# A change to a kernel

A Trainium2 kernel in raw Bass. Each change is traced through the code before it is run; then its result is given, and at the end why.

## The inputs

From the reference program:

~~~python
kernel_name = 'mk_seq_preln_d1_jaxref_r8_008e20'
~~~

The reference program's inputs, by name, type and shape:

~~~text
L0_attn_x: float32 [32, 256, 128]
L0_attn_W_in: float32 [512, 128]
L0_attn_conv_w: float32 [256, 1, 4]
L0_attn_conv_b: float32 [256]
L0_attn_W_gate: float32 [96, 256]
L0_attn_W_delta: float32 [256, 64]
L0_attn_delta_bias: float32 [256]
L0_attn_A_log: float32 [256, 16]
L0_attn_D: float32 [256]
L0_attn_W_out: float32 [128, 256]
L0_ffn_gate_w: float32 [8, 128]
L0_ffn_w_gate: float32 [8, 128, 176]
L0_ffn_w_up: float32 [8, 128, 176]
L0_ffn_w_down: float32 [8, 176, 128]
L0_ffn_sw_gate: float32 [128, 352]
L0_ffn_sw_up: float32 [128, 352]
L0_ffn_sw_down: float32 [352, 128]
~~~

## The kernel

This version passes the check below. Parts that the changes do not touch are left out, as marked.

~~~python
from contextlib import ExitStack
import concourse.bass as bass
from concourse import mybir
ALU = mybir.AluOpType
ACT = mybir.ActivationFunctionType
AX = mybir.AxisListType
F32 = mybir.dt.float32
F32R = mybir.dt.float32r
P = 128
SEQS, T, DIM = 32, 256, 128
HIDDEN, STATES, RANK, TAPS = 256, 16, 64, 4
HALVES = HIDDEN // P
TILES = T // P
GS = 4
CB = P // GS
JB = P // CB
# ... lines 17 to 19 left out
EXPERTS, WIDTH, SHARED = 8, 176, 352
ROUTED = EXPERTS * WIDTH
FEATURES = ROUTED + SHARED
RCHUNKS = ROUTED // P
CHUNKS = -(-FEATURES // P)
LAST = FEATURES - (CHUNKS - 1) * P
ORDER = list(range(RCHUNKS, CHUNKS)) + list(range(RCHUNKS))
NSH = CHUNKS - RCHUNKS
COMBS = -(-RCHUNKS // 2)
PARTS = 2
PRODUCTS = ((0, 0), (1, 0), (0, 1))
EPS = 1e-5
# ... lines 32 to 38 stand in the diff
def comb_chunks(i):
    return list(range(2 * i, min(2 * i + 2, RCHUNKS)))
def build(nc, x, W_in, conv_w, conv_b, W_gate, W_delta, delta_bias, A_log, Dskip, W_out,
          gate_w, w_gate, w_up, w_down, sw_gate, sw_up, sw_down, out):
    with ExitStack() as ctx:
        def sb(name, shape, dt=F32):
            return ctx.enter_context(nc.sbuf_tensor(name, shape, dt))
        def sem(name):
            return ctx.enter_context(nc.semaphore(name))
        features = sb("features", [P, CHUNKS, T])
        state = sb("state", [P, RS, JB, T])
        read = sb("read", [P, RR, JB, T])
        rep = [sb(f"rep{i}", [P, HALVES * JB, 2, T]) for i in range(2)]
# ... lines 52 to 69 left out
        eps = sb("eps", [P, 1])
# ... lines 71 to 75 left out
        router = sb("router", [DIM, EXPERTS])
# ... lines 77 to 79 left out
        ident = sb("ident", [P, P])
        sum_sel = sb("sum_sel", [P, CB])
        before = sb("before", [P, EXPERTS, EXPERTS])
# ... lines 83 to 86 left out
        mean_var = sb("mean_var", [P, 2 * TILES, 2])
        neg_mean = sb("neg_mean", [P, 2 * TILES])
        log_var = sb("log_var", [P, 2 * TILES])
        rstd = sb("rstd", [P, 2 * TILES])
        shift = sb("shift", [P, 2 * TILES])
# ... lines 92 to 94 left out
        gate = [sb(f"gate{i}", [P, HALVES, T]) for i in range(2)]
        g_sb = sb("g_sb", [GATES, T])
        z_e = sb("z_e", [P, HALVES, T])
        z_relu = sb("z_relu", [P, HALVES, T])
        dd = sb("dd", [P, HALVES, 2, T])
# ... lines 100 to 102 left out
        x1 = [sb(f"x1_{i}", [P, TILES, DIM]) for i in range(2)]
        xn2 = sb("xn2", [P, TILES, DIM])
        xn2T_parts = [[sb(f"xn2T{b}_part{i}", [DIM, T], F32R) for i in range(PARTS)] for b in range(2)]
        logit = sb("logit", [P, TILES, EXPERTS])
        ahead = sb("ahead", [P, TILES * EXPERTS, 2, EXPERTS])
        top = sb("top", [P, TILES])
        shifted = sb("shifted", [P, TILES, EXPERTS])
        expd = sb("expd", [P, TILES, EXPERTS])
        total = sb("total", [P, TILES])
        picked = sb("picked", [P, TILES, EXPERTS])
        denom = sb("denom", [P, TILES])
        comb_parts = sb("comb_parts", [P, TILES, LOW + EXPERTS], F32R)
        combT = sb("combT", [LOW + EXPERTS, T], F32R)
        g_silu = [sb(f"g_silu{i}", [P, T]) for i in range(3)]
        result = [sb(f"result{i}", [P, TILES, DIM]) for i in range(2)]
        decay_ps = ctx.enter_context(nc.psum_tensor("decay_ps", [P, 2, JB, T], F32))
        banks = [ctx.enter_context(nc.psum_tensor(f"work{i}_ps", [P, 512], F32)) for i in range(3)]
# ... lines 120 to 124 left out
        xn2T_ps = banks[0][:, 0:T]
        gate_ps = banks[1]
        combT_ps = banks[1][0:LOW + EXPERTS, 0:T]
        proj_ps = banks[2][:, 0:TILES * DIM]
        z_ps = banks[2][:].rearrange("p (c t) -> p c t", c=HALVES)
        xnT_ps = banks[2][:, 0:T]
        logit_ps = banks[1][:, 0:16].rearrange("p (j e) -> p j e", j=TILES)
        rank_ps = banks[1][:, 16:32]
        picked_sum_ps = banks[1][:, 32:34]
        inv_ps = banks[1][:, 34:36]
        comb_ps = banks[1][:, 48:64].rearrange("p (j e) -> p j e", j=TILES)
        equal_ps = banks[1][:, 128:256]
# ... lines 137 to 146 left out
        weights_ready = sem("weights_ready")
        decay_zero = sem("decay_zero")
        x_loaded = [sem(f"x_loaded{i}") for i in range(RX)]
# ... lines 150 to 156 stand in the diff
        ln2_done = sem("ln2_done")
        xnT_mm = sem("xnT_mm")
        xnT_high = sem("xnT_high")
# ... lines 160 to 162 left out
        gate_mm = sem("gate_mm")
        gate_done = sem("gate_done")
        g_mm = sem("g_mm")
        g_done = sem("g_done")
# ... lines 167 to 171 left out
        z_exp_done = sem("z_exp_done")
        z_one_done = sem("z_one_done")
# ... lines 174 to 177 left out
        du_done = sem("du_done")
        dd_done = sem("dd_done")
        rep_in = [sem(f"rep_in{i}") for i in range(HALVES)]
# ... lines 181 to 185 left out
        y_taken = sem("y_taken")
        proj_mm = sem("proj_mm")
        x1_done = sem("x1_done")
        xn2T_mm = sem("xn2T_mm")
        xn2T_high = sem("xn2T_high")
# ... lines 191 to 196 stand in the diff
        comb_split = sem("comb_split")
        combT_mm = sem("combT_mm")
        combT_done = sem("combT_done")
        gu_mm = sem("gu_mm")
        silu_done = sem("silu_done")
        h_done = sem("h_done")
        cb_mm = sem("cb_mm")
        hc_done = sem("hc_done")
# ... lines 205 to 233 left out
        def count(value):
            return max(value, 0)
# ... lines 236 to 283 left out
        def _(pool):
# ... lines 285 to 309 left out
            def body(k, on):
                def inject_group(n, q):
# ... lines 312 to 315 left out
                    pool.wait_ge(state_done, count(at - RI + 1))
                    du_all = rep[n % 2][:, half * JB:(half + 1) * JB, 1, :]
                    b_all = bc[n % 2][:, 0, g, :].unsqueeze(1).broadcast_to([P, JB, T])
                    pool.tensor_tensor(inject[:, at % RI], du_all, b_all, ALU.mult).then_inc(inject_done, 1)
                def read_group(n, q):
# ... lines 321 to 324 left out
                    pool.wait_ge(sum_done, count(at - RR + 1))
                    c_all = bc[n % 2][:, 1, g, :].unsqueeze(1).broadcast_to([P, JB, T])
                    pool.tensor_tensor(read[:, at % RR], state[:, at % RS], c_all, ALU.mult).then_inc(read_done, 1)
                for q in range(GROUPS):
                    if q + 2 < GROUPS and on(0):
                        inject_group(k, q + 2)
                    if q + 2 >= GROUPS and on(1):
# ... lines 332 to 338 stand in the diff
        @block.scalar
        def _(act):
# ... lines 341 to 344 left out
            act.activation(neg_a[:], turned_a, ACT.Exp).then_inc(prep_a, 1)
            for half in range(HALVES):
                cols = slice(half * P, (half + 1) * P)
                act.copy(wo[0][:, half, :], turned_ps[:, 2, cols]).then_inc(weights_ready, 1)
                act.copy(wout[:, half, :], turned_ps[:, 2, (2 + half) * P:(3 + half) * P]).then_inc(weights_ready, 1)
                act.copy(wg[:, half, :], turned_ps[:, 3, half * P:half * P + GATES]).then_inc(weights_ready, 1)
                act.copy(wdelta[:, half, :],
                         turned_ps[0:RANK, 3, (2 + half) * P:(3 + half) * P]).then_inc(weights_ready, 1)
            act.wait_ge(weights_ready, WEIGHT_STEPS)
            def body(k, on):
                f = k - 2
                def silu(m):
                    r, at = rows(ORDER[m]), CHUNKS * f + m
                    act.wait_ge(gu_mm, at + 1)
                    act.wait_ge(h_done, count(at - 2))
                    act.activation(g_silu[m % 3][0:r, :], banks[BANK[m]][0:r, 0:T], ACT.Silu).then_inc(silu_done, 1)
                def decays(n, q):
                    half, g = divmod(q, SG)
                    at = GROUPS * n + q
                    act.wait_ge(rep_in[half], 16 * JB * (n + 1))
                    act.wait_ge(state_done, count(at - 1))
                    for j in range(JB):
                        col = (g * HALVES + half) * JB + j
                        last = act.activation(decay_ps[:, at % 2, j, 1:T], rep[n % 2][:, half * JB + j, 0, 1:T], ACT.Exp,
                                              scale=neg_a[:, col:col + 1])
                    last.then_inc(decay_done, 1)
                if on(1) or on(-2):
                    act.preload_act_table_set("silu_and_others")
                if on(1):
                    n = k + 1
                    act.wait_ge(conv_mm, n + 1)
                    act.wait_ge(sum_done, count(GROUPS * (n - 2) + SG + 1))
                    for half in range(HALVES):
                        last = act.activation(u[n % 2][:, half, :], conv_ps[:, half * T:(half + 1) * T], ACT.Silu,
                                              bias=conv_bias[:, half:half + 1])
# ... lines 380 to 388 stand in the diff
                    act.wait_ge(bc_out, 16 * n)
                    act.wait_ge(z_mm, n)
                    act.copy(g_sb[:], g_ps).then_inc(g_done, 1)
                if on(-2):
                    silu(1)
                    silu(2)
                    silu(3)
                    silu(4)
                if on(1) and not on(0):
# ... lines 398 to 404 stand in the diff
                    n = k + 1
                    act.wait_ge(z_mm, n + 1)
                    act.wait_ge(delta_done, n)
                    for half in range(HALVES):
                        last = act.activation(z_e[:, half, :], z_ps[:, half, :], ACT.Abs, bias=delta_b[:, half:half + 1])
                    last.then_inc(z_abs_done, 1)
                    for half in range(HALVES):
# ... lines 412 to 447 stand in the diff
                    act.wait_ge(xnT_mm, n)
                    for j in range(TILES):
                        last = act.activation(xn[:, j, :], x_in[n % RX][:, j, :], ACT.Identity, scale=rstd[:, j:j + 1],
                                              bias=shift[:, j:j + 1])
# ... lines 452 to 495 stand in the diff
            steps(body)
        @block.vector
        def _(dve):
            for part in xnT_parts:
                dve.memset(part[:, 0:TAPS - 1].bitcast(F32), 0.0).then_inc(prep, 1)
            dve.memset(comb_parts[:].bitcast(F32), 0.0).then_inc(prep, 1)
            dve.memset(mean_var[:], 1.0).then_inc(prep, 1)
            dve.memset(eps[:], EPS).then_inc(prep, 1)
            dve.wait_ge(w_loaded, 16 * len(setup_loads))
            for half in range(HALVES):
                for tap in range(TAPS):
                    dve.tensor_scalar(wconv_rows[:, half, tap, :], win_rows[:, half, :],
                                      taps[:, half, tap:tap + 1], None, ALU.mult).then_inc(prep, 1)
# ... lines 509 to 532 left out
            def body(k, on):
                f = k - 2
                def scan(q):
                    at = GROUPS * k + q
                    dve.wait_ge(decay_done, at + 1)
                    dve.wait_ge(inject_done, at + 1)
                    dve.wait_ge(read_done, count(at - RS + 1))
                    dve.tensor_tensor_scan(state[:, at % RS].rearrange("p j t -> p (j t)"),
                                           decay_ps[:, at % 2].rearrange("p j t -> p (j t)"),
                                           inject[:, at % RI].rearrange("p j t -> p (j t)"), 0.0,
                                           ALU.mult, ALU.add).then_inc(state_done, 1)
                def gated_up(m):
                    r, at = rows(ORDER[m]), CHUNKS * f + m
                    dve.wait_ge(silu_done, at + 1)
                    dve.wait_ge(down_mm, count(at - CHUNKS + 1))
                    dve.tensor_tensor(features[0:r, ORDER[m], :], g_silu[m % 3][0:r, :], banks[BANK[m]][0:r, T:2 * T],
                                      ALU.mult).then_inc(h_done, 1)
                def weigh(i):
                    chunks = comb_chunks(i)
                    to = features[:, chunks[0]:chunks[-1] + 1, :].rearrange("p c t -> p (c t)")
                    dve.wait_ge(cb_mm, COMBS * f + i + 1)
                    dve.wait_ge(h_done, CHUNKS * f + NSH + chunks[-1] + 1)
                    dve.tensor_tensor(to, to, banks[COMB_BANK[i]][:, 0:len(chunks) * T], ALU.mult).then_inc(hc_done, 1)
                def take_y(n, half):
                    dve.wait_ge(sum_done, GROUPS * n + SG * (half + 1))
                    dve.wait_ge(proj_mm, n)
                    dve.wait_ge(gate_done, n + 1)
                    dve.tensor_tensor(y_gated[:, half, :], y_ps, gate[n % 2][:, half, :], ALU.mult).then_inc(y_taken, 1)
# ... lines 561 to 569 stand in the diff
                    dve.wait_ge(stored[n % 2], 16 * (n // 2))
                    dve.tensor_tensor(result[n % 2][:].rearrange("p j d -> p (j d)"), down_ps,
                                      x1[n % 2][:].rearrange("p j d -> p (j d)"), ALU.add).then_inc(result_done, 1)
                if on(2):
                    n = k + 2
                    dve.wait_ge(x_loaded[n % RX], 16 * (n // RX + 1))
                    for j in range(TILES):
                        last = dve.bn_stats(stats1[:, j, :], x_in[n % RX][:, j, :])
                    last.then_inc(stats_done, 1)
                if on(-2):
                    gated_up(1)
# ... lines 581 to 587 stand in the diff
                    gated_up(2)
                if on(0):
                    scan(1)
                if on(-2):
                    gated_up(3)
                if on(-1):
                    n = k - 1
                    dve.wait_ge(proj_mm, n + 1)
                    dve.tensor_tensor(x1[n % 2][:].rearrange("p j d -> p (j d)"), proj_ps,
                                      x_in[n % RX][:].rearrange("p j d -> p (j d)"), ALU.add).then_inc(x1_done, 1)
                if on(-2):
                    gated_up(4)
                if on(-1):
                    n = k - 1
                    dve.wait_ge(x1_done, n + 1)
                    for j in range(TILES):
# ... lines 604 to 610 stand in the diff
                    dve.wait_ge(ffn_high, PARTS)
                    dve.tensor_tensor(ffn_gate[1][:], gate_staged, ffn_gate[0][:].bitcast(F32),
                                      ALU.subtract).then_inc(ffn_ready, 1)
                    dve.tensor_tensor(ffn_up[1][:], up_staged, ffn_up[0][:].bitcast(F32),
                                      ALU.subtract).then_inc(ffn_ready, 1)
                if on(0):
                    scan(2)
                if on(1):
                    n = k + 1
# ... lines 620 to 625 stand in the diff
                    n = k + 1
                    dve.wait_ge(z_log_done, n + 1)
                    dve.wait_ge(z_lost_done, n + 1)
                    dve.tensor_tensor(z_ps, z_ps, z_e[:], ALU.subtract).then_inc(z_sum_done, 1)
                    dve.wait_ge(z_sum_done, n + 1)
                    dve.tensor_tensor(z_ps, z_ps, z_relu[:], ALU.add).then_inc(delta_done, 1)
                    dve.wait_ge(delta_done, n + 1)
# ... lines 633 to 643 stand in the diff
                if on(-2):
                    gated_up(5)
                    gated_up(6)
                    gated_up(7)
                if on(0):
                    scan(5)
                if on(-2):
                    for m in range(8, CHUNKS):
                        gated_up(m)
# ... lines 653 to 695 stand in the diff
                    n = k + 2
                    dve.wait_ge(xnT_high, n + 1)
                    dve.tensor_tensor(xnT_parts[1][:, TAPS - 1:], xnT_ps, xnT_parts[0][:, TAPS - 1:].bitcast(F32),
# ... lines 699 to 727 stand in the diff
            pe.wait_ge(w_loaded, 16 * len(setup_loads))
            pe.wait_ge(consts, 5)
            pe.wait_ge(prep, PARTS + 3 + HALVES * TAPS)
            for half in range(HALVES):
                cols = slice(half * P, (half + 1) * P)
                for tap in range(TAPS):
                    pe.transpose(turned_ps[:, half, tap * P:(tap + 1) * P], wconv_rows[:, half, tap, :], ident[:])
                pe.transpose(turned_ps[:, 2, cols], win_rows[:, HALVES + half, :], ident[:])
                pe.transpose(turned_ps[:, 2, (2 + half) * P:(3 + half) * P], wout_rows[:, cols], ident[:])
                pe.transpose(turned_ps[:, 3, half * P:half * P + GATES], wgate_rows[:, cols],
                             ident[0:GATES, 0:GATES])
                pe.transpose(turned_ps[0:RANK, 3, (2 + half) * P:(3 + half) * P], wdelta_rows[:, half, :], ident[:])
            pe.transpose(banks[0][:, 0:EXPERTS], router_rows, ident[0:EXPERTS, 0:EXPERTS])
            pe.transpose(turned_vectors, vector_rows, ident[0:3 * HALVES, 0:3 * HALVES])
            arows = HALVES * JB * SG
            pe.transpose(turned_a, a_log_rows, ident[0:arows, 0:arows]).then_inc(turned, 1)
            pe.wait_ge(weights_ready, WEIGHT_STEPS)
            def body(k, on):
                f = k - 2
                def sum_states(n, q):
                    half, g = divmod(q, SG)
                    at = GROUPS * n + q
                    if g == 0:
                        pe.matmul(y_ps, skip[:, half, :], u[n % 2][:, half, :], start=True, stop=False,
                                  skip_group_check=True)
                    pe.wait_ge(read_done, at + 1)
                    for j in range(JB):
                        last = pe.matmul(y_ps[j * CB:(j + 1) * CB, :], sum_sel[:], read[:, at % RR, j, :],
                                         start=False, stop=(g == SG - 1), skip_group_check=True)
                    last.then_inc(sum_done, 1)
                def gate_up(m, n):
                    chunk, r, bank = ORDER[m], rows(ORDER[m]), banks[BANK[m]]
                    for side, weights in enumerate((ffn_gate, ffn_up)):
                        for w, d in PRODUCTS:
                            last = pe.matmul(bank[0:r, side * T:(side + 1) * T],
                                             weights[w][:, chunk * P:chunk * P + r], xn2T_parts[n % 2][d][:],
                                             start=(w + d == 0), stop=(d == 1))
                    last.then_inc(gu_mm, 1)
                def taken(m):
                    return CHUNKS * f + m + 1
                def spread_comb(i):
                    pe.wait_ge(combT_done, f + 1)
                    for at, chunk in enumerate(comb_chunks(i)):
                        last = pe.matmul(banks[COMB_BANK[i]][:, at * T:(at + 1) * T], csel[:, chunk * P:(chunk + 1) * P],
                                         combT[:], start=True, stop=True)
                    last.then_inc(cb_mm, 1)
                def down(m):
                    chunk, r = ORDER[m], rows(ORDER[m])
                    if chunk < RCHUNKS:
                        pe.wait_ge(hc_done, COMBS * f + chunk // 2 + 1)
                    else:
                        pe.wait_ge(h_done, taken(m))
                    fresh = m == 0 and not on(0)
                    for j in range(TILES):
                        last = pe.matmul(down_ps[:, j * DIM:(j + 1) * DIM], features[0:r, chunk, j * P:(j + 1) * P],
                                         ffn_down[0:r, chunk, :], start=fresh and j == 0, stop=(m == CHUNKS - 1),
                                         skip_group_check=True)
                    last.then_inc(down_mm, 1)
                if on(1):
                    n = k + 1
                    pe.wait_ge(u_done, n + 1)
                    for half in range(HALVES):
                        last = pe.matmul(g_ps, wg[:, half, :], u[n % 2][:, half, :], start=(half == 0),
# ... lines 791 to 811 stand in the diff
                if on(-1):
                    n = k - 1
                    if on(-2):
                        pe.wait_ge(h_done, taken(2))
                    pe.wait_ge(y_taken, HALVES * (n + 1))
                    for j in range(TILES):
                        for half in range(HALVES):
                            last = pe.matmul(proj_ps[:, j * DIM:(j + 1) * DIM], y_gated[:, half, j * P:(j + 1) * P],
                                             wout[:, half, :], start=(half == 0), stop=(half == HALVES - 1))
                    last.then_inc(proj_mm, 1)
                if on(0):
                    pe.wait_ge(y_taken, HALVES * k)
                    pe.wait_ge(result_done, count(k - 2))
                    sum_states(k, 0)
                if on(1):
                    n = k + 1
                    pe.wait_ge(g_done, n + 1)
                    if on(-1):
                        pe.wait_ge(x1_done, k)
                    for half in range(HALVES):
                        last = pe.matmul(z_ps[:, half, :], wdelta[:, half, :], g_sb[0:RANK, :], start=True, stop=True)
# ... lines 833 to 859 stand in the diff
                    if on(1):
                        pe.wait_ge(dd_done, k + 2)
                    elif on(-1):
                        pe.wait_ge(x1_done, k)
                    else:
                        pe.wait_ge(h_done, taken(2))
                    gate_up(7, f)
                    for m, freed in ((8, 5), (9, 6), (10, 7), (11, 8), (12, 9), (13, 10)):
                        pe.wait_ge(h_done, taken(freed))
                        gate_up(m, f)
                if on(1):
                    n = k + 1
                    if on(-2):
                        pe.wait_ge(h_done, taken(11))
                    else:
                        pe.wait_ge(gate_done, n)
                    for half in range(HALVES):
                        for w, d in PRODUCTS:
                            last = pe.matmul(gate_ps[:, half * T:(half + 1) * T], wo[w][:, half, :],
                                             xnT_parts[d][:, TAPS - 1:], start=(w + d == 0), stop=(d == 1))
                    last.then_inc(gate_mm, 1)
                if on(0):
                    pe.wait_ge(y_taken, HALVES * k + 1)
                    sum_states(k, 4)
                if on(-2):
                    pe.wait_ge(h_done, taken(12))
                    spread_comb(0)
                    pe.wait_ge(h_done, taken(13))
                    spread_comb(1)
                    if not on(0):
                        pe.wait_ge(y_taken, HALVES * SEQS)
                        pe.wait_ge(result_done, f)
# ... lines 892 to 909 stand in the diff
                    pe.wait_ge(hc_done, COMBS * f + 1)
                    spread_comb(2)
                    pe.wait_ge(hc_done, COMBS * f + 2)
                    spread_comb(3)
                    for m in range(3, 7):
                        down(m)
                    pe.wait_ge(hc_done, COMBS * f + 3)
                    spread_comb(4)
                    pe.wait_ge(hc_done, COMBS * f + 4)
# ... lines 919 to 929 stand in the diff
                        pe.wait_ge(hc_done, COMBS * (f + 1))
                    elif on(1):
                        pe.wait_ge(dd_done, k + 2)
                    pe.wait_ge(ln1_done, n + 1)
# ... lines 934 to 942 stand in the diff
                    pe.wait_ge(xnT_high, n + 1)
                    for half in range(HALVES):
                        for w, d in PRODUCTS:
                            if d == 1:
                                pe.wait_ge(xnT_low, n + 1)
                            for tap in range(TAPS):
                                last = pe.matmul(conv_ps[:, half * T:(half + 1) * T], wconv[w][:, half, tap, :],
                                                 xnT_parts[d][:, tap:tap + T], start=(w + d + tap == 0),
# ... lines 951 to 962 stand in the diff
        'L0_ffn_w_up', 'L0_ffn_w_down', 'L0_ffn_sw_gate', 'L0_ffn_sw_up', 'L0_ffn_sw_down']
def kernel(**inputs):
# ... lines 965 to 978 left out
~~~

## The check

Each version is built for the chip and then run in the instruction-level simulator with its race detector on. The run must end, and the outputs must be finite and agree with the reference within bounds. A version can fail by a data race, a semaphore race, a deadlock, NaN or inf, wrong values, a read of memory that it has not written, or a refusal by the build. The simulator fills memory that was never written with NaN and refuses most reads of bytes that still belong to an earlier tile.

## Change 1, to the kernel above

~~~diff
--- before.py
+++ after.py
@@ -32,7 +32,7 @@
 SCALE = 2.5
 LOW = 32
 RX, RI, RS, RR = 5, 4, 3, 3
-BANK = [2, 1, 2, 0, 1, 1, 0, 2, 1, 0, 2, 1, 0, 2]
+BANK = [2, 0, 2, 1, 0, 1, 0, 2, 1, 0, 2, 1, 0, 2]
 COMB_BANK = [0, 2, 0, 2, 0, 2]
 def rows(chunk):
     return P if chunk < CHUNKS - 1 else LAST
@@ -150,7 +150,7 @@
         stats_done = sem("stats_done")
         ln1_var = sem("ln1_var")
         ln2_var = sem("ln2_var")
-        ln_log = sem("ln_log")
+        ln_small = sem("ln_small")
         ln_rstd = sem("ln_rstd")
         ln_shift = sem("ln_shift")
         ln1_done = sem("ln1_done")
@@ -191,6 +191,8 @@
         xn2T_low = sem("xn2T_low")
         logit_mm = sem("logit_mm")
         rank_steps = sem("rank_steps")
+        tied_done = sem("tied_done")
+        rank_done = sem("rank_done")
         shifted_done = sem("shifted_done")
         expd_done = sem("expd_done")
         comb_steps = sem("comb_steps")
@@ -332,7 +334,7 @@
                         inject_group(k + 1, q + 2 - GROUPS)
                     if on(0):
                         read_group(k, q)
-                    if q == 1 and (on(2) or on(-1)):
+                    if q == 5 and (on(2) or on(-1)):
                         pool.wait_ge(ln_rstd, k + 3)
                         pool.tensor_tensor(shift[:], neg_mean[:], rstd[:], ALU.mult).then_inc(ln_shift, 1)
             steps(body)
@@ -380,9 +382,6 @@
                     last.then_inc(u_done, 1)
                 if on(-2):
                     silu(0)
-                    act.wait_ge(combT_mm, f + 1)
-                    act.wait_ge(cb_mm, COMBS * f)
-                    act.copy(combT[:], combT_ps).then_inc(combT_done, 1)
                 if on(1):
                     n = k + 1
                     act.wait_ge(g_mm, n + 1)
@@ -398,7 +397,11 @@
                     act.wait_ge(ffn_loaded, 16 * len(ffn_loads))
                     act.copy(ffn_gate[0][:], gate_staged).then_inc(ffn_high, 1)
                     act.copy(ffn_up[0][:], up_staged).then_inc(ffn_high, 1)
-                act.preload_act_table_set("natural_log_exp_and_others")
+                if on(1) or on(0) or on(-2):
+                    act.preload_act_table_set("exp_and_others")
+                if on(-2):
+                    act.wait_ge(shifted_done, f + 1)
+                    act.activation(expd[:], shifted[:], ACT.Exp).then_inc(expd_done, 1)
                 if on(0):
                     decays(k, 2)
                 if on(1):
@@ -412,36 +415,58 @@
                         act.activation(z_relu[:, half, :], z_ps[:, half, :], ACT.Relu, bias=delta_b[:, half:half + 1])
                     act.wait_ge(z_abs_done, n + 1)
                     act.activation(z_e[:], z_e[:], ACT.Exp, scale=-1.0).then_inc(z_exp_done, 1)
+                    act.wait_ge(z_exp_done, n + 1)
+                    act.activation(z_ps, z_e[:], ACT.Identity, bias=1.0).then_inc(z_one_done, 1)
+                if on(0):
+                    decays(k, 3)
+                if on(-2):
+                    act.wait_ge(combT_mm, f + 1)
+                    act.wait_ge(cb_mm, COMBS * f)
+                    act.copy(combT[:], combT_ps).then_inc(combT_done, 1)
+                if on(0):
+                    decays(k, 4)
                 if on(2) or on(-1):
+                    act.preload_act_table_set("natural_log")
                     act.wait_ge(ln_shift, k + 2)
                     if on(2):
                         act.wait_ge(ln1_var, TILES * (k + 3))
                     if on(-1):
                         act.wait_ge(ln2_var, TILES * k)
-                    act.activation(log_var[:], mean_var[:, :, 1], ACT.Ln, bias=eps[:, 0:1]).then_inc(ln_log, 1)
-                    act.activation(neg_mean[:], mean_var[:, :, 0], ACT.Copy, scale=-1.0)
-                if on(1):
-                    n = k + 1
-                    act.wait_ge(z_exp_done, n + 1)
-                    act.activation(z_ps, z_e[:], ACT.Identity, bias=1.0).then_inc(z_one_done, 1)
-                if on(2) or on(-1):
-                    act.wait_ge(ln_log, k + 3)
-                    act.activation(rstd[:], log_var[:], ACT.Exp, scale=-0.5).then_inc(ln_rstd, 1)
-                if on(0):
-                    decays(k, 3)
+                    act.activation(log_var[:], mean_var[:, :, 1], ACT.Ln, bias=eps[:, 0:1]).then_inc(ln_small, 1)
+                    act.activation(neg_mean[:], mean_var[:, :, 0], ACT.Copy, scale=-1.0).then_inc(ln_small, 1)
                 if on(1):
                     n = k + 1
                     act.wait_ge(z_lost_done, n + 1)
                     act.activation(z_ps, z_ps, ACT.Ln).then_inc(z_log_done, 1)
-                if on(-1):
-                    n = k - 1
-                    act.wait_ge(ln_shift, k + 3)
-                    act.wait_ge(xn2T_mm, n)
-                    for j in range(TILES):
-                        last = act.activation(xn2[:, j, :], x1[n % 2][:, j, :], ACT.Identity,
-                                              scale=rstd[:, TILES + j:TILES + j + 1],
-                                              bias=shift[:, TILES + j:TILES + j + 1])
-                    last.then_inc(ln2_done, 1)
+                if on(1) or on(-2):
+                    act.preload_act_table_set("silu_and_others")
+                if on(-2):
+                    silu(5)
+                    silu(6)
+                if on(1):
+                    n = k + 1
+                    act.wait_ge(du_done, n + 1)
+                    for half in range(HALVES):
+                        act.wait_ge(rep_in[half], 16 * JB * n)
+                    act.copy(dd[:, :, 0, :], z_ps).then_inc(dd_done, 1)
+                if on(-2):
+                    for m in range(7, CHUNKS):
+                        silu(m)
+                if on(1):
+                    n = k + 1
+                    act.wait_ge(gate_mm, n + 1)
+                    act.wait_ge(y_taken, count(HALVES * (n - 1)))
+                    act.activation(gate[n % 2][:].rearrange("p c t -> p (c t)"), gate_ps[:],
+                                   ACT.Silu).then_inc(gate_done, 1)
+                if on(2) or on(-1):
+                    act.preload_act_table_set("exp_and_others")
+                if on(0):
+                    decays(k, 5)
+                if on(2) or on(-1):
+                    act.wait_ge(ln_small, 2 * (k + 3))
+                    act.activation(rstd[:], log_var[:], ACT.Exp, scale=-0.5).then_inc(ln_rstd, 1)
+                if on(0):
+                    decays(k, 6)
                 if on(2):
                     n = k + 2
                     act.wait_ge(ln_shift, k + 3)
@@ -452,44 +477,25 @@
                     last.then_inc(ln1_done, 1)
                 if on(-1):
                     n = k - 1
-                    act.wait_ge(xn2T_mm, n + 1)
-                    act.wait_ge(gu_mm, count(CHUNKS * (n - 1)))
-                    act.copy(xn2T_parts[n % 2][0][:], xn2T_ps).then_inc(xn2T_high, 1)
-                if on(0):
-                    decays(k, 4)
-                if on(1):
-                    n = k + 1
-                    act.wait_ge(du_done, n + 1)
-                    for half in range(HALVES):
-                        act.wait_ge(rep_in[half], 16 * JB * n)
-                    act.copy(dd[:, :, 0, :], z_ps).then_inc(dd_done, 1)
-                if on(0):
-                    decays(k, 5)
-                if on(1) or on(-2):
-                    act.preload_act_table_set("silu_and_others")
-                if on(-2):
-                    for m in range(5, CHUNKS):
-                        silu(m)
-                if on(1):
-                    n = k + 1
-                    act.wait_ge(gate_mm, n + 1)
-                    act.wait_ge(y_taken, count(HALVES * (n - 1)))
-                    act.activation(gate[n % 2][:].rearrange("p c t -> p (c t)"), gate_ps[:],
-                                   ACT.Silu).then_inc(gate_done, 1)
-                act.preload_act_table_set("natural_log_exp_and_others")
-                if on(0):
-                    decays(k, 6)
+                    act.wait_ge(ln_shift, k + 3)
+                    act.wait_ge(xn2T_mm, n)
+                    for j in range(TILES):
+                        last = act.activation(xn2[:, j, :], x1[n % 2][:, j, :], ACT.Identity,
+                                              scale=rstd[:, TILES + j:TILES + j + 1],
+                                              bias=shift[:, TILES + j:TILES + j + 1])
+                    last.then_inc(ln2_done, 1)
+                if on(0):
+                    decays(k, 7)
                 if on(2):
                     n = k + 2
                     act.wait_ge(xnT_mm, n + 1)
                     act.wait_ge(gate_mm, n)
                     act.copy(xnT_parts[0][:, TAPS - 1:], xnT_ps).then_inc(xnT_high, 1)
-                if on(0):
-                    decays(k, 7)
                 if on(-1):
                     n = k - 1
-                    act.wait_ge(shifted_done, n + 1)
-                    act.activation(expd[:], shifted[:], ACT.Exp).then_inc(expd_done, 1)
+                    act.wait_ge(xn2T_mm, n + 1)
+                    act.wait_ge(gu_mm, count(CHUNKS * (n - 1)))
+                    act.copy(xn2T_parts[n % 2][0][:], xn2T_ps).then_inc(xn2T_high, 1)
                 if on(1):
                     decays(k + 1, 0)
                     decays(k + 1, 1)
@@ -561,9 +567,27 @@
                 if on(0):
                     scan(0)
                 if on(-2):
+                    dve.wait_ge(logit_mm, f + 1)
+                    dve.tensor_copy(logit[:], logit_ps).then_inc(rank_steps, 1)
+                    dve.tensor_reduce(top[:], logit_ps, AX.X, ALU.max).then_inc(rank_steps, 1)
                     gated_up(0)
+                    dve.wait_ge(rank_steps, 4 * f + 2)
+                    dve.tensor_tensor(shifted[:], logit_ps, top[:].unsqueeze(2).broadcast_to([P, TILES, EXPERTS]),
+                                      ALU.subtract).then_inc(shifted_done, 1)
+                    theirs = logit[:].unsqueeze(2).broadcast_to([P, TILES, EXPERTS, EXPERTS])
+                    mine = logit_ps.unsqueeze(3).broadcast_to([P, TILES, EXPERTS, EXPERTS])
+                    dve.tensor_tensor(equal_ps.rearrange("p (j e o) -> p j e o", j=TILES, e=EXPERTS), theirs, mine,
+                                      ALU.is_equal).then_inc(rank_steps, 1)
+                    dve.tensor_tensor(ahead[:, :, 0, :].rearrange("p (j e) o -> p j e o", j=TILES), theirs, mine,
+                                      ALU.is_gt).then_inc(rank_steps, 1)
                 if on(-1):
                     take_y(k - 1, 1)
+                if on(-2):
+                    dve.wait_ge(rank_steps, 4 * f + 4)
+                    dve.tensor_tensor(ahead[:, :, 1, :].rearrange("p (j e) o -> p j e o", j=TILES),
+                                      equal_ps.rearrange("p (j e o) -> p j e o", j=TILES, e=EXPERTS),
+                                      before[:].unsqueeze(1).broadcast_to([P, TILES, EXPERTS, EXPERTS]),
+                                      ALU.mult).then_inc(tied_done, 1)
                 if on(-3):
                     n = k - 3
                     dve.wait_ge(down_mm, CHUNKS * (n + 1))
@@ -581,7 +605,7 @@
                 if on(2):
                     n = k + 2
                     dve.wait_ge(stats_done, n + 1 + count(k - 1))
-                    dve.wait_ge(ln_rstd, k + 2)
+                    dve.wait_ge(ln_small, 2 * (k + 2))
                     for j in range(TILES):
                         dve.bn_aggr(mean_var[:, j, :], stats1[:, j, :]).then_inc(ln1_var, 1)
                 if on(-2):
@@ -604,7 +628,7 @@
                         last = dve.bn_stats(stats2[:, j, :], x1[n % 2][:, j, :])
                     last.then_inc(stats_done, 1)
                     dve.wait_ge(stats_done, min(k + 3, SEQS) + n + 1)
-                    dve.wait_ge(ln_rstd, k + 2)
+                    dve.wait_ge(ln_small, 2 * (k + 2))
                     for j in range(TILES):
                         dve.bn_aggr(mean_var[:, TILES + j, :], stats2[:, j, :]).then_inc(ln2_var, 1)
                 if on(1) and not on(0):
@@ -620,6 +644,33 @@
                     dve.wait_ge(z_one_done, n + 1)
                     dve.scalar_tensor_tensor(out=z_e[:], in0=z_ps, scalar=1.0, in1=z_e[:], op0=ALU.subtract,
                                              op1=ALU.subtract).then_inc(z_lost_done, 1)
+                if on(-2):
+                    dve.wait_ge(tied_done, f + 1)
+                    dve.tensor_reduce(rank_ps, ahead[:].rearrange("p r w o -> p r (w o)"), AX.X,
+                                      ALU.add).then_inc(rank_done, 1)
+                    dve.wait_ge(expd_done, f + 1)
+                    dve.tensor_reduce(total[:], expd[:], AX.X, ALU.add).then_inc(comb_steps, 1)
+                    dve.wait_ge(rank_done, f + 1)
+                    dve.scalar_tensor_tensor(out=picked[:].rearrange("p j e -> p (j e)"), in0=rank_ps, scalar=1.5,
+                                             in1=expd[:].rearrange("p j e -> p (j e)"), op0=ALU.is_lt,
+                                             op1=ALU.mult).then_inc(comb_steps, 1)
+                    dve.wait_ge(comb_steps, 6 * f + 2)
+                    dve.tensor_reduce(picked_sum_ps, picked[:], AX.X, ALU.add).then_inc(comb_steps, 1)
+                    dve.wait_ge(comb_steps, 6 * f + 3)
+                    dve.scalar_tensor_tensor(out=denom[:], in0=total[:], scalar=1e-20, in1=picked_sum_ps, op0=ALU.mult,
+                                             op1=ALU.add).then_inc(comb_steps, 1)
+                    dve.wait_ge(comb_steps, 6 * f + 4)
+                    dve.reciprocal(inv_ps, denom[:]).then_inc(comb_steps, 1)
+                    dve.wait_ge(comb_steps, 6 * f + 5)
+                    dve.scalar_tensor_tensor(out=comb_ps, in0=picked[:], scalar=SCALE,
+                                             in1=inv_ps.unsqueeze(2).broadcast_to([P, TILES, EXPERTS]), op0=ALU.mult,
+                                             op1=ALU.mult).then_inc(comb_steps, 1)
+                    dve.wait_ge(comb_steps, 6 * f + 6)
+                    dve.wait_ge(combT_mm, f)
+                    dve.tensor_copy(comb_parts[:, :, 0:EXPERTS], comb_ps).then_inc(comb_split, 1)
+                    dve.wait_ge(comb_split, 2 * f + 1)
+                    dve.tensor_tensor(comb_parts[:, :, LOW:], comb_ps, comb_parts[:, :, 0:EXPERTS].bitcast(F32),
+                                      ALU.subtract).then_inc(comb_split, 1)
                 if on(0):
                     scan(3)
                 if on(1):
@@ -633,11 +684,6 @@
                     for half in range(HALVES):
                         dve.wait_ge(rep_in[half], 16 * JB * n)
                     dve.tensor_tensor(dd[:, :, 1, :], z_ps, u[n % 2][:], ALU.mult).then_inc(du_done, 1)
-                if on(-1):
-                    n = k - 1
-                    dve.wait_ge(xn2T_high, n + 1)
-                    dve.tensor_tensor(xn2T_parts[n % 2][1][:], xn2T_ps, xn2T_parts[n % 2][0][:].bitcast(F32),
-                                      ALU.subtract).then_inc(xn2T_low, 1)
                 if on(0):
                     scan(4)
                     take_y(k, 0)
@@ -653,43 +699,8 @@
                 if on(0):
                     scan(6)
                 if on(-2):
-                    weigh(0)
-                    weigh(1)
-                    weigh(2)
-                if on(-1):
-                    n = k - 1
-                    dve.wait_ge(logit_mm, n + 1)
-                    dve.tensor_copy(logit[:], logit_ps).then_inc(rank_steps, 1)
-                    dve.tensor_reduce(top[:], logit_ps, AX.X, ALU.max).then_inc(rank_steps, 1)
-                if on(-2):
-                    weigh(3)
-                if on(-1):
-                    n = k - 1
-                    dve.wait_ge(rank_steps, 6 * n + 2)
-                    dve.tensor_tensor(shifted[:], logit_ps, top[:].unsqueeze(2).broadcast_to([P, TILES, EXPERTS]),
-                                      ALU.subtract).then_inc(shifted_done, 1)
-                    theirs = logit[:].unsqueeze(2).broadcast_to([P, TILES, EXPERTS, EXPERTS])
-                    mine = logit_ps.unsqueeze(3).broadcast_to([P, TILES, EXPERTS, EXPERTS])
-                    dve.tensor_tensor(equal_ps.rearrange("p (j e o) -> p j e o", j=TILES, e=EXPERTS), theirs, mine,
-                                      ALU.is_equal).then_inc(rank_steps, 1)
-                    dve.tensor_tensor(ahead[:, :, 0, :].rearrange("p (j e) o -> p j e o", j=TILES), theirs, mine,
-                                      ALU.is_gt).then_inc(rank_steps, 1)
-                if on(-2):
-                    weigh(4)
-                if on(-1):
-                    n = k - 1
-                    dve.wait_ge(rank_steps, 6 * n + 3)
-                    dve.tensor_tensor(ahead[:, :, 1, :].rearrange("p (j e) o -> p j e o", j=TILES),
-                                      equal_ps.rearrange("p (j e o) -> p j e o", j=TILES, e=EXPERTS),
-                                      before[:].unsqueeze(1).broadcast_to([P, TILES, EXPERTS, EXPERTS]),
-                                      ALU.mult).then_inc(rank_steps, 1)
-                if on(-2):
-                    weigh(5)
-                if on(-1):
-                    n = k - 1
-                    dve.wait_ge(rank_steps, 6 * n + 5)
-                    dve.tensor_reduce(rank_ps, ahead[:].rearrange("p r w o -> p r (w o)"), AX.X,
-                                      ALU.add).then_inc(rank_steps, 1)
+                    for i in range(COMBS):
+                        weigh(i)
                 if on(0):
                     scan(7)
                 if on(2):
@@ -699,29 +710,9 @@
                                       ALU.subtract).then_inc(xnT_low, 1)
                 if on(-1):
                     n = k - 1
-                    dve.wait_ge(expd_done, n + 1)
-                    dve.wait_ge(rank_steps, 6 * n + 6)
-                    dve.scalar_tensor_tensor(out=picked[:].rearrange("p j e -> p (j e)"), in0=rank_ps, scalar=1.5,
-                                             in1=expd[:].rearrange("p j e -> p (j e)"), op0=ALU.is_lt,
-                                             op1=ALU.mult).then_inc(comb_steps, 1)
-                    dve.tensor_reduce(total[:], expd[:], AX.X, ALU.add).then_inc(comb_steps, 1)
-                    dve.wait_ge(comb_steps, 6 * n + 2)
-                    dve.tensor_reduce(picked_sum_ps, picked[:], AX.X, ALU.add).then_inc(comb_steps, 1)
-                    dve.wait_ge(comb_steps, 6 * n + 3)
-                    dve.scalar_tensor_tensor(out=denom[:], in0=total[:], scalar=1e-20, in1=picked_sum_ps, op0=ALU.mult,
-                                             op1=ALU.add).then_inc(comb_steps, 1)
-                    dve.wait_ge(comb_steps, 6 * n + 4)
-                    dve.reciprocal(inv_ps, denom[:]).then_inc(comb_steps, 1)
-                    dve.wait_ge(comb_steps, 6 * n + 5)
-                    dve.scalar_tensor_tensor(out=comb_ps, in0=picked[:], scalar=SCALE,
-                                             in1=inv_ps.unsqueeze(2).broadcast_to([P, TILES, EXPERTS]), op0=ALU.mult,
-                                             op1=ALU.mult).then_inc(comb_steps, 1)
-                    dve.wait_ge(comb_steps, 6 * n + 6)
-                    dve.wait_ge(combT_mm, n)
-                    dve.tensor_copy(comb_parts[:, :, 0:EXPERTS], comb_ps).then_inc(comb_split, 1)
-                    dve.wait_ge(comb_split, 2 * n + 1)
-                    dve.tensor_tensor(comb_parts[:, :, LOW:], comb_ps, comb_parts[:, :, 0:EXPERTS].bitcast(F32),
-                                      ALU.subtract).then_inc(comb_split, 1)
+                    dve.wait_ge(xn2T_high, n + 1)
+                    dve.tensor_tensor(xn2T_parts[n % 2][1][:], xn2T_ps, xn2T_parts[n % 2][0][:].bitcast(F32),
+                                      ALU.subtract).then_inc(xn2T_low, 1)
             steps(body)
         @block.tensor
         def _(pe):
@@ -791,21 +782,15 @@
                                          stop=(half == HALVES - 1))
                     last.then_inc(g_mm, 1)
                 if on(-2):
-                    pe.wait_ge(comb_split, 2 * f + 2)
-                    for j in range(TILES):
-                        last = pe.transpose(combT_ps[:, j * P:(j + 1) * P], comb_parts[:, j, :].bitcast(F32), ident[:])
-                    last.then_inc(combT_mm, 1)
+                    if on(1):
+                        pe.wait_ge(g_done, k + 2)
+                    gate_up(1, f)
                 if on(-1):
                     sum_states(k - 1, GROUPS - 1)
                 if on(-2):
-                    pe.wait_ge(combT_done, f + 1)
-                    gate_up(1, f)
                     pe.wait_ge(h_done, taken(0))
                     gate_up(2, f)
-                    if on(1):
-                        pe.wait_ge(g_done, k + 2)
-                    else:
-                        pe.wait_ge(hc_done, COMBS * f - 1)
+                    pe.wait_ge(tied_done, f + 1)
                     gate_up(3, f)
                     pe.wait_ge(h_done, taken(1))
                     gate_up(4, f)
@@ -833,27 +818,19 @@
                     last.then_inc(z_mm, 1)
                 if on(-2):
                     pe.wait_ge(h_done, taken(4))
+                    gate_up(6, f)
+                if on(0):
+                    sum_states(k, 1)
+                if on(-2):
+                    pe.wait_ge(comb_split, 2 * f + 2)
+                    for j in range(TILES):
+                        last = pe.transpose(combT_ps[:, j * P:(j + 1) * P], comb_parts[:, j, :].bitcast(F32), ident[:])
+                    last.then_inc(combT_mm, 1)
+                if on(0):
+                    sum_states(k, 2)
+                if on(-2):
+                    pe.wait_ge(combT_done, f + 1)
                     gate_up(5, f)
-                if on(0):
-                    sum_states(k, 1)
-                if on(-1):
-                    n = k - 1
-                    if on(-2):
-                        pe.wait_ge(h_done, taken(3))
-                    elif on(1):
-                        pe.wait_ge(g_done, k + 2)
-                    pe.wait_ge(ln2_done, n + 1)
-                    for j in range(TILES):
-                        last = pe.transpose(xn2T_ps[:, j * P:(j + 1) * P], xn2[:, j, :], ident[:])
-                    last.then_inc(xn2T_mm, 1)
-                if on(0):
-                    sum_states(k, 2)
-                if on(-2):
-                    if on(-1):
-                        pe.wait_ge(xn2T_low, k)
-                    else:
-                        pe.wait_ge(h_done, taken(3))
-                    gate_up(6, f)
                 if on(0):
                     sum_states(k, 3)
                 if on(-2):
@@ -892,18 +869,6 @@
                     down(0)
                     down(1)
                     down(2)
-                if on(-1):
-                    n = k - 1
-                    if on(1):
-                        pe.wait_ge(gate_done, k + 2)
-                    elif on(-2):
-                        pe.wait_ge(h_done, taken(11))
-                    pe.wait_ge(xn2T_low, n + 1)
-                    for j in range(TILES):
-                        for d in range(PARTS):
-                            last = pe.matmul(logit_ps[:, j, :], xn2T_parts[n % 2][d][:, j * P:(j + 1) * P].bitcast(F32),
-                                             router[:], start=(d == 0), stop=(d == PARTS - 1))
-                    last.then_inc(logit_mm, 1)
                 if on(0):
                     sum_states(k, 5)
                 if on(-2):
@@ -919,11 +884,6 @@
                     spread_comb(5)
                     down(7)
                     down(8)
-                if on(0):
-                    sum_states(k, 6)
-                if on(-2):
-                    for m in range(9, CHUNKS):
-                        down(m)
                 if on(2):
                     n = k + 2
                     if on(-2):
@@ -934,9 +894,24 @@
                     for j in range(TILES):
                         last = pe.transpose(xnT_ps[:, j * P:(j + 1) * P], xn[:, j, :], ident[:])
                     last.then_inc(xnT_mm, 1)
+                if on(-1):
+                    n = k - 1
                     if on(-2):
                         pe.wait_ge(hc_done, COMBS * f + 5)
-                    elif on(-1):
+                    elif on(1):
+                        pe.wait_ge(g_done, k + 2)
+                    pe.wait_ge(ln2_done, n + 1)
+                    for j in range(TILES):
+                        last = pe.transpose(xn2T_ps[:, j * P:(j + 1) * P], xn2[:, j, :], ident[:])
+                    last.then_inc(xn2T_mm, 1)
+                if on(0):
+                    sum_states(k, 6)
+                if on(-2):
+                    for m in range(9, CHUNKS):
+                        down(m)
+                if on(2):
+                    n = k + 2
+                    if on(-1):
                         pe.wait_ge(xn2T_low, k)
                     elif on(1):
                         pe.wait_ge(g_done, k + 2)
@@ -951,12 +926,23 @@
                                                  stop=(d == 1 and tap == TAPS - 1))
                     last.then_inc(conv_mm, 1)
                 if on(-1):
+                    n = k - 1
+                    pe.wait_ge(xn2T_low, n + 1)
+                    if on(1):
+                        pe.wait_ge(gate_done, k + 2)
+                    elif on(-2):
+                        pe.wait_ge(h_done, taken(11))
+                    for j in range(TILES):
+                        for d in range(PARTS):
+                            last = pe.matmul(logit_ps[:, j, :], xn2T_parts[n % 2][d][:, j * P:(j + 1) * P].bitcast(F32),
+                                             router[:], start=(d == 0), stop=(d == PARTS - 1))
+                    last.then_inc(logit_mm, 1)
                     if k == 1:
                         pe.wait_ge(ffn_ready, PARTS)
                         pe.wait_ge(ffn_loaded, 16 * len(ffn_loads))
                     if not on(2) and on(-2):
                         pe.wait_ge(hc_done, COMBS * (f + 1))
-                    gate_up(0, k - 1)
+                    gate_up(0, n)
             steps(body)
 _INS = ['L0_attn_x', 'L0_attn_W_in', 'L0_attn_conv_w', 'L0_attn_conv_b', 'L0_attn_W_gate', 'L0_attn_W_delta',
         'L0_attn_delta_bias', 'L0_attn_A_log', 'L0_attn_D', 'L0_attn_W_out', 'L0_ffn_gate_w', 'L0_ffn_w_gate',
~~~

### Trace

1. The hunks in order.
 - BANK: entries 1, 3, 4 change (chunk m=1 to bank 0, m=3 to bank 1, m=4 to bank 0).
 - `ln_log` becomes `ln_small`; `tied_done` and `rank_done` are new.
 - Pool: the `shift` multiply moves from q==1 to q==5.
 - Scalar: the `combT` copy moves after `decays(k, 3)`, `expd` moves to the f side after silu(4), and Ln and rstd are split. `xn2` and the `xn2T` copy move late, and the preload sets change.
 - Vector: the rank and comb chain moves from stage -1 to stage -2, and the `ln_small` waits replace `ln_rstd`. `xn2T_low` moves last.
 - Tensor: the `combT` transpose, gate_up(5), `xn2T` transpose, logits and gate_up(0) are re-placed.

2. Stage meaning: on(d) concerns sequence k+d, so n=k-1 at on(-1) and f=k-2 at on(-2). The first trip must be k=-2, since on(2) then gives n=0. Logits of n=k-1 are made at the end of trip k and read at trip k+1 as f=k-1. The same index is used, so `logit_mm >= f+1` is consistent.

3. LN counters. `ln_small` receives 2 per trip with on(2) or on(-1). Is trip k's target 2(k+3)? At k=-2 it is 2, correct. The trips with on(2) are k=-2..29 and with on(-1) k=1..32, contiguous -2..32. bn_aggr waits for `2*(k+2)`, which is 0 at k=-2. `ln_rstd` is at k+3 after each trip, matching Pool's `ln_rstd, k + 3`. `ln_shift, k + 2` before Ln orders the previous Pool read of `neg_mean` and `rstd`. `log_var` is rewritten after the rstd Exp, because `ln_shift` follows `ln_rstd`. Closed.

4. `rstd` and `shift` overwrite. The new rstd Exp could overtake the previous readers of `rstd` on ScalarE, the xn and xn2 activations. Those are earlier on the same strict FIFO queue and their completions reach PE through `ln1_done` and `ln2_done`. Pool writes `shift` after `ln_rstd`, and the previous trip's xn read it earlier in ACT order. The Trainium skill gives ScalarE strict FIFO, and the intervening ACT waits (`xnT_mm`, `xn2T_mm`) carry `ln*_done` through PE. Closed.

5. Pool at q==5 may block. Pool waits for `ln_rstd k+3`, which comes from ACT after decays(k,5). Before it Pool issues inject(k+1,…) and read_group(k,5), in that order. ACT's decays(k,5) waits `state_done >= 8k+4`, so scans through 3. Read_group(k,5) needs scan(5), which needs decays(k,5) and inject(k,5), both earlier. Pool then blocks until rstd, directly after decays(k,5). ACT needs nothing else from Pool there. The `mean_var` producers are bn_aggr, earlier on DVE, and ACT's Ln wait is met by them. Closed.

6. ACT and DVE over the z chain at a steady k. ACT: z Abs, Relu, Exp, one, decays(3), `combT_mm` wait, `combT`, decays(4), Ln(log_var), `z_lost_done`, Ln z. DVE: scan(2), z_lost, comb chain, scan(3), z_sum after `z_log_done`.
 - decays(k,4) waits `state_done >= 8k+3`, scan(2), which is before the comb chain.
 - `combT_mm` needs `comb_split 2f+2` from the DVE comb chain. That chain needs `expd_done`, issued earlier on ACT, and `tied_done`.
 - decays(k,3) precedes the `combT` wait and needs state through 8k+2, scan(1).
 
 No cycle between ACT and DVE.

7. PE before the `combT` transpose: gate_up(6), sum_states(k,1), transpose, sum_states(k,2), `combT_done`, gate_up(5), sum_states(k,3).
 - gate_up(6) is in bank 0 and waits `h_done taken(4)`. gated_up(4) on DVE is before the z chain.
 - sum_states(k,1) needs read_group(k,1), so scan(1). Pool at q=1 also needs inject(k,3), whose RI slots need `state_done` at 8k+0.
 - After `combT_done`, gate_up(5) in bank 1 runs; silu(5) and silu(6) need it. ACT copied `combT` before them. sum_states(k,2) needs only scan(2).
 - DVE scan(3) needs decays(k,3). Its `read_done` condition for slot 8k+3 asks 8k+1, Pool read_group(k,0). Closed.

8. The g counters: order of gate_up index versus `gu_mm`. PE order is 0 (previous trip), 1,2,3,4,6,5,7,…. Is `silu(m)` counting at CHUNKS*f+m+1 consistent with 6 before 5? silu(5) waits `gu_mm >= 14f+6`. The sixth increment after 0,1,2,3,4 is gate_up(6), not gate_up(5). PE's issue is

 gate_up(6, f) under `taken(4)`, then the transpose, then gate_up(5, f).

 So does silu(5) start on bank BANK[5]=1 before gate_up(5)? ACT order holds silu(5) behind the `combT` copy, decays(4), Ln, and the preloads. It is not behind gate_up(5). With `gu_mm` at 14f+6 already, silu(5) is not held by gate_up(5) at all unless another wait on ACT comes between.

9. Check the printed bank: BANK after the change is [2,0,2,1,0,1,0,2,1,...], so m=5 is bank 1, m=6 is bank 0. Bank 1 holds `combT_ps` at that time. ACT waits after the copy: decays(k,4) waits `rep_in` and `state_done`; then `ln_shift`, `ln1_var`, `ln2_var`, `z_lost_done`. None depends on gate_up(5).

 On PE, `combT_done` and then six matmuls with 256 columns follow the copy. Is the order forced some other way? In tail trips with not on(0) and not on(1), ACT goes from the `combT` copy nearly straight to silu(5). At k=33 (f=31) on(2), on(1), on(0), on(-1) are all false, since SEQS=32 and k-1=32 is out of range. Then ACT has `combT` copy, then the preload, then silu(5), while PE starts gate_up(5) only once `combT_done` arrives.

 So silu(5) reads bank 1 columns 0..255 during or before gate_up(5) writes them. Those columns still hold `combT_ps`. The final trip therefore has an unordered TensorE write and ScalarE read in one bank and quadrant.

10. Does gate_up(5) rely on anything else to be ordered? Its pre-waits are `combT_done` only. The increment silu(5) needs is the count 14f+6, met by gate_up(6). silu(6) waits 14f+7, met by gate_up(5), and it reads bank 0; that one is harmless. gated_up(5) on DVE waits `silu_done`, reads `banks[1][..., T:2T]`, the up side, which gate_up(5) writes with its last three matmuls; also unordered. In the before version the order was 5 then 6, so the count matched m.

 One `gu_mm` semaphore is incremented by one engine, PE, whose matmuls complete in program order, so the wait is ordered with a definite increment. It is simply met by the wrong chunk. That is a memory race rather than a semaphore race.

11. The remaining places, briefly.
 - Bank 1: logits for n are written at the end of trip k after `gate_done k+2`. Ranks sit there until `tied_done`, which releases gate_up(3) in bank 1. `logit_ps` readers finish by `tied_done` in DVE order. gate_up(3) writes columns 0..511, then `rank_ps`, `picked_sum_ps`, `inv_ps` and `comb_ps` are written by DVE into bank 1 after gated_up(3) has read it. gated_up(3) precedes that chain in DVE order and needs silu(3). Then PE waits `comb_split 2f+2`, covering those reads. Consistent.
 - Bank 0: gate_up(1) at the start is ordered behind `g_done k+2`; gate_up(4) follows `taken(1)`, gate_up(6) follows `taken(4)`. Consistent. gate_up(8) waits `taken(5)` in bank 1, gate_up(9) `taken(6)` in bank 0. The latter values count `h_done`, which DVE issues in order 5, 6, so they match.
 - `expd` reads `shifted` after `shifted_done f+1`; `comb_steps` has six increments per f, and `rank_steps` four. Consistent.

12. Finding, as a forecast. The riskiest access is silu(5) reading bank 1. Its `gu_mm` wait at 14f+6 is satisfied by gate_up(6), so no ordering ties it or gated_up(5) to gate_up(5)'s matmuls. This holds on every trip with on(-2), first at k=2, f=0. With the race detector on, the unordered PSUM write and read should be reported before wrong outputs are compared. No deadlock was found ahead of it. The expected first failure is a data race; wrong values rank second.

Verdict before the run: it fails with a data race (chance of passing: 4 in 100).

### Result

The version failed with a data race.

~~~text
PsumBankConflict: PSUM bank conflict (core 0): Activation READ(work1_ps) and the earlier PE WRITE(work1_ps) both use PSUM bank 5, partitions 0-31, and nothing orders them: the earlier instruction is PE instruction #296 and engine Activation is only synchronized with PE instructions through #286.
Prior Instruction I-13309 :  PE Matmult out=[dt.float32@work1_ps_set+256:[[512, 128], [1, 256]]] in=[dt.float32r@xn2T0_part1_set:[[256, 128], [1, 256]], dt.float32r@ffn_up0_set+256:[[1760, 128], [1, 128]]] start_tensor_calc=False stop_tensor_calc=True tile_size=(128, 128) tile_position=(0, 0)  update:S[gu_mm]++1
Current Instruction I-3276 : ACT Activation wait:S[h_done]>=3 out=[dt.float32@g_silu2_set:[[256, 128], [1, 256]]] in=[dt.float32@work1_ps_set:[[512, 128], [1, 256]], 0, 1, 0] func=ActivationFunctionType.Silu  update:S[silu_done]++1
~~~

## Trying a fix

Step 8 found it: `h_done>=3` and `g_silu2` mark silu(5) at f=0; PE #296 is gate_up(5)'s last matmul, while ACT's synchronization ends at #286. silu(5) must count gate_up(6) and gate_up(5). A hidden deadlock needs repair too: silu(11) awaits gated_up(8), behind scan(5), which awaits decays(k, 5).

~~~diff
--- before.py
+++ after.py
@@ -358,5 +358,5 @@
                 def silu(m):
                     r, at = rows(ORDER[m]), CHUNKS * f + m
-                    act.wait_ge(gu_mm, at + 1)
+                    act.wait_ge(gu_mm, at + (2 if m == 5 else 1))
                     act.wait_ge(h_done, count(at - 2))
                     act.activation(g_silu[m % 3][0:r, :], banks[BANK[m]][0:r, 0:T], ACT.Silu).then_inc(silu_done, 1)
@@ -692,9 +692,8 @@
                     gated_up(6)
                     gated_up(7)
-                if on(0):
-                    scan(5)
-                if on(-2):
                     for m in range(8, CHUNKS):
                         gated_up(m)
+                if on(0):
+                    scan(5)
                 if on(0):
                     scan(6)
~~~

silu(5) now waits for 14f+7, reached only after gate_up(5); silu(6) needs that count already. ACT issued the combT copy earlier, so this wait adds no cycle. From k=2, scan(5) follows gated_up(13), matching ACT's order of silu(13), gate, decays(k, 5). The preceding PE and Pool work needs no scan(5); Pool's read group 5 merely waits longer. Main risk: another ordering fault hidden in the moved chains or left-out DMA code. Chance of passing: 80 in 100.

The patched version passed the check.

The passing run confirms both moves together: the silu wait counts chunk 5, and trips with `on(0)` and `on(-2)` finish. The unpatched deadlock was never run, so the `scan(5)` move is supported by the printed order and not by a test of its own; the patched version was not run on a chip. PE's order, the banks and ACT's late `decays(k, 5)` stay. Given up: `scan(5)` ahead of `gated_up(8)` to `gated_up(13)`.

## Why change 1 failed

A shared count names a chunk only in issue order, as the code's arithmetic shows. Before the change PE issued 5 before 6. On a chip, the Trainium skill's PSUM page makes overlapping accesses a `PSUM_COLLISION` that spoils the read; an early read gets old bank contents.

Two in-order queues must not close a cycle of waits: before, ACT issued `decays(k, 5)` ahead of `silu(5)` to `silu(13)`, so `decays(k, 5)`, which `scan(5)` needs, waited for none of those silus.

The trace in hindsight. Steps 8 and 9 decided it, and the result settles `silu(5)` at f=0.

Step 6, "No cycle between ACT and DVE", is false. ACT reaches `decays(k, 5)` only after all its silus, while DVE's `scan(5)` holds back `gated_up(8)`, which `silu(11)` needs. This is a deadlock at k=2, not run because the race stops first; the patched version moves `scan(5)` behind `gated_up(13)`.

Step 5, "Before it Pool issues inject(k+1,…)", is false: with eight groups a trip, q=5 issues `inject_group(k, 7)`, and the groups of k+1 come at q=6 and q=7, after the `ln_rstd` wait. Its "Closed" falls with the same deadlock, since `decays(k, 5)` and the rstd Exp behind it are never reached.

Step 7, "silu(5) and silu(6) need it", is false for `silu(5)`, as step 8 corrects.

Step 10, "also unordered", and step 12's repeat for `gated_up(5)` are false with on(0): `take_y(k, 0)` first waits `sum_done` for 8k+4, from `sum_states(k, 3)`, issued after `gate_up(5, f)`. They hold at k=32 and 33.

Three details are also false. Step 1 lists `gate_up(0)` as re-placed, but it stays the last call of PE's trip. Step 9 calls k=33 the final trip; it is the last with on(-2), and DVE's on(-3) block needs k=34 for sequence 31. Step 11, "Ranks sit there until `tied_done`", is false: the logits and `equal_ps` sit there, and `rank_ps` is written only after that count.

To carry over. When a change reorders producers that share one counting semaphore, recount which producer meets each consumer's target. When decays move behind silus on one queue, follow the `h_done` waits through the scans on the other.
